# A change to a kernel

A Trainium2 kernel in raw Bass. Each change is traced through the code before it is run; then its result is given, and at the end why.

## The inputs

The reference program's inputs, by name, type and shape:

~~~text
x: float32 [16, 256, 256]
ctx_1024: float32 [16, 120, 256]
g_xattn: float32 [1]
g_ffn: float32 [1]
L0_xattn_pe: float32 [512, 64]
L0_xattn_W_in: float32 [256, 256]
L0_xattn_b_in: float32 [256]
L0_xattn_g_ln: float32 [256]
L0_xattn_beta_ln: float32 [256]
L0_xattn_Wp1: float32 [64, 320]
L0_xattn_bp1: float32 [320]
L0_xattn_Wp2: float32 [320, 256]
L0_xattn_bp2: float32 [256]
L0_xattn_a: float32 [1]
L0_xattn_g1: float32 [256]
L0_xattn_be1: float32 [256]
L0_xattn_W1a: float32 [256, 512]
L0_xattn_b1a: float32 [512]
L0_xattn_W1b: float32 [512, 256]
L0_xattn_b1b: float32 [256]
L0_xattn_g2: float32 [256]
L0_xattn_be2: float32 [256]
L0_xattn_W2a: float32 [256, 512]
L0_xattn_b2a: float32 [512]
L0_xattn_W2b: float32 [512, 256]
L0_xattn_b2b: float32 [256]
L0_ffn_Wm: float32 [256, 256]
L0_ffn_bm: float32 [256]
L0_ffn_expert_emb: float32 [32, 16]
L0_ffn_W1: float32 [16, 32, 128]
L0_ffn_b1: float32 [16, 128]
L0_ffn_W2: float32 [16, 128, 32]
L0_ffn_b2: float32 [16, 32]
L0_ffn_Wo: float32 [256, 256]
L0_ffn_bo: float32 [256]
~~~

## The kernel

This version passes the check below. Parts that the changes do not touch are left out, as marked.

~~~python
import itertools
from contextlib import ExitStack
import numpy as np
import concourse.bass as bass
from concourse import mybir
ALU = mybir.AluOpType
ACT = mybir.ActivationFunctionType
AX = mybir.AxisListType
F32 = mybir.dt.float32
F16 = mybir.dt.float16
NB = 8
NC = 32
CH = 8
L = 316
K2 = 60
SL = CH * 256
TR = 5
SC = 64.0
EPS = 1e-5
# ... lines 20 to 22 left out
C_G1, C_BE1, C_B1A, C_G2, C_BE2, C_B2A, C_BM = 0, 2, 4, 8, 10, 12, 16
C_BP1, C_BP2, C_A, C_GX, C_GF, C_B2 = 18, 21, 23, 24, 25, 26
# ... lines 25 to 59 stand in the diff
            out += [("head", s - 2, g) for g in range(2)]
# ... lines 61 to 76 left out
def flamingo_kernel(nc, xd, ctxT, peT, wp1, wp2, win, w1a, w1b, w2a, w2b, wm, wo,
                    ew1, ew2, eb, cols, rows, ident, ramp, tvec, ones, out):
    with ExitStack() as ctx:
        def sb(name, cols_, dt=F32):
            return ctx.enter_context(nc.sbuf_tensor(name, [128, cols_], dt))
        def sem(name):
            return ctx.enter_context(nc.semaphore(name))
        XR = sb("XR", 8192)
        DC = sb("DC", 8192)
        RA = sb("RA", 16384)
        WK = sb("WK", 11264)
        W1 = {h: sb("W1" + h, 2048, F16) for h in "hl"}
        W2 = {h: sb("W2" + h, 2048, F16) for h in "hl"}
        WM = {h: sb("WM" + h, 512, F16) for h in "hl"}
        WO = {h: sb("WO" + h, 512, F16) for h in "hl"}
        EB = {h: sb("EB" + h, 64, F16) for h in "hl"}
# ... lines 93 to 99 stand in the diff
        RMP = sb("RMP", 512)
        SM = sb("SM", 512)
        PT = ctx.enter_context(nc.psum_tensor("PT", [128, 1024], F32))
        PA = ctx.enter_context(nc.psum_tensor("PA", [128, 2048], F32))
# ... lines 104 to 110 stand in the diff
        wnd = RA[:, 3648:4160]
# ... lines 112 to 124 stand in the diff
               for j, h in enumerate("hl")} for i in range(2)]
        XF = [WK[:, 5120 + 512 * k:5632 + 512 * k] for k in range(2)]
        S = {h: WK[:, 6144 + 1024 * j:6144 + 1024 * j + 1024].bitcast(F16) for j, h in enumerate("hl")}
        SF = [WK[:, 8192 + 512 * i:8192 + 512 * i + 512] for i in range(4)]
        SMX = WK[:, 10240:11264]
# ... lines 130 to 135 stand in the diff
        RX, RQ, RF = SXA[:, 512:1024], SXB[:, 0:512], SXB[:, 512:1024]
# ... lines 137 to 141 left out
        PR = [WK[:, 7168:7680], WK[:, 7680:8192], DC[:, 4608:5120]]
        AC = [WK[:, 8192 + 512 * i:8192 + 512 * i + 512] for i in range(2)]
        CM = {h: WK[:, 9216 + 512 * j:9216 + 512 * j + 512].bitcast(F16) for j, h in enumerate("hl")}
        OB = [DC[:, 1024 * i + 512:1024 * i + 1024] for i in range(2)]
        PRE = [PA[:, 0:1024], PA[:, 1024:2048], PT[:, :]]
        pt_list = transposer_uses()
# ... lines 148 to 155 stand in the diff
            return PB[:, 512 * i:512 * i + 512]
        def row(i):
            return RZ[:, 256 * i:256 * i + 256]
# ... lines 159 to 162 left out
        def heads_of(b):
            return {h: WSP[:, 1024 * b + 512 * j:1024 * b + 512 * j + 512].bitcast(F16) for j, h in enumerate("hl")}
        def iteration(n):
# ... lines 166 to 172 stand in the diff
        s_out = [sem(f"s_out{u}") for u in range(2)]
        p_hid, p_tap, p_ctx, p_turn, p_l1, p_l2 = (sem("p_" + n) for n in ("hid", "tap", "ctx", "turn", "l1", "l2"))
        p_conv, p_flip, p_head, p_lg, p_wt = (sem("p_" + n) for n in ("conv", "flip", "head", "lg", "wt"))
# ... lines 176 to 195 stand in the diff
        def xt_freed(t):
# ... lines 197 to 210 left out
        def sync_program(sp):
# ... lines 212 to 214 left out
            def load_T(c):
                if c < TR:
                    sp.wait_ge(s_wp, 64)
                else:
                    sp.wait_ge(p_conv, c - TR + 1)
                for a in range(2):
                    for i in range(2):
                        src = bass.AP(tensor=wpd, offset=(2 * a + i) * 256 * L + c * CH * L, ap=[[1, K2], [L, CH], [1, 256]])
                        sp.dma_start(slot(c)[a * K2:(a + 1) * K2, i * SL:(i + 1) * SL].rearrange("p (d n) -> p d n", n=256),
                                     src).then_inc(l_T[c % TR], 16)
# ... lines 225 to 231 left out
            sp.dma_start(RA[0:64, 1344:1600], wp2[256:320, :]).then_inc(l_h2, 16)
            sp.dma_start(RA[:, 1600:2112], tvec).then_inc(l_h2, 16)
# ... lines 234 to 254 stand in the diff
            sp.dma_start(XR[:, 4096:4608], by_part(wm)).then_inc(l_w2, 16)
# ... lines 256 to 286 stand in the diff
                sp.wait_ge(g_hlo, 2 * b + 2)
# ... lines 288 to 307 left out
        def tensor_program(pe):
            def take_pt(*use):
                i = pt_at[use]
                if i >= 2:
                    pe.wait_ge(*pt_freed(*pt_list[i - 2]))
                return pt(*use)
# ... lines 314 to 332 left out
            def context(p):
# ... lines 334 to 339 left out
                for b in range(4):
                    bb = 4 * p + b
                    for k in range(2):
                        a = pe.matmul(PA[0:120, 512 * q0 + 256 * b:512 * q0 + 256 * b + 256],
                                      DC[:, 1920 * k + 120 * bb:1920 * k + 120 * bb + 120],
# ... lines 345 to 353 stand in the diff
            def layer1(j, t, w):
                pe.wait_ge(a_hi, 2 * t + 2)
                pe.wait_ge(g_lo, 2 * t + 2)
# ... lines 357 to 404 stand in the diff
            def heads(b):
                t = turn3(b)
# ... lines 407 to 409 left out
                for g in range(2):
                    bank = take_pt("head", b, g)
# ... lines 412 to 432 left out
            taps(0)
# ... lines 434 to 470 stand in the diff
                    if s == 2:
# ... lines 472 to 476 left out
                if s >= 2:
                    if s == 2:
                        pe.wait_ge(v_eb, 1)
# ... lines 480 to 486 stand in the diff
                b, g, e = iteration(n)
# ... lines 488 to 493 left out
                if k == 0:
                    pe.wait_ge(l_one, 16)
                    pe.wait_ge(l_w3, 32)
                    pe.wait_ge(a_ew, 2)
# ... lines 498 to 505 stand in the diff
                hb = HB[n % NH]
# ... lines 507 to 513 left out
            def finish(b, t):
# ... lines 515 to 518 left out
                                  start=(i == 0), stop=(i == 5))
# ... lines 520 to 531 stand in the diff
            heads(7)
# ... lines 533 to 547 left out
            for t in range(4):
                finish(NB - 1, t)
        def vector_program(ve):
# ... lines 551 to 557 stand in the diff
                for t in range(4):
                    a = ve.bn_stats(sm[:, 6 * t:6 * t + 6], src[:, 256 * t:256 * t + 256])
                a.then_inc(v_st, 1)
            def norm_aggr(i):
                sm, mv, rs = place(i)
                ve.wait_ge(v_st, i + 1)
                for t in range(4):
                    a = ve.bn_aggr(mv[:, 2 * t:2 * t + 2], sm[:, 6 * t:6 * t + 6])
                a.then_inc(v_ag, 1)
            def norm_eps(i):
# ... lines 568 to 610 stand in the diff
                elif step == 1:
                    norm_aggr(i)
                elif step == 2:
                    norm_eps(i)
                else:
# ... lines 616 to 622 stand in the diff
                elif step == 1:
                    norm_aggr(i)
# ... lines 625 to 638 left out
            def context(p):
# ... lines 640 to 646 left out
                for b in range(4):
                    bb = 4 * p + b
# ... lines 649 to 675 stand in the diff
                    ve.wait_ge(v_w2l, 2)
                elif b == 4:
# ... lines 678 to 682 left out
                ve.scalar_tensor_tensor(out=XR[:, 1024 * b:1024 * b + 1024], in0=PB[:, :], scalar=1.0 / SC,
                                        in1=XN0[b % 3], op0=ALU.mult, op1=ALU.add).then_inc(v_out, 1)
# ... lines 685 to 691 stand in the diff
                ve.wait_ge(l_x[1][b % 2], 16 * (b // 2 + 1))
                ve.scalar_tensor_tensor(out=xs, in0=XR[:, 1024 * b:1024 * b + 1024], scalar=GX, in1=xs,
# ... lines 694 to 711 left out
            def route(b, i):
# ... lines 713 to 756 left out
                else:
                    ve.wait_ge(v_rt, v + 13)
                    if b:
# ... lines 760 to 788 stand in the diff
                a = ve.bn_aggr(zmv[0:120, 2 * bb:2 * bb + 2], zst[0:120, 6 * bb:6 * bb + 6])
# ... lines 790 to 797 stand in the diff
            for bb in range(8, 16):
# ... lines 799 to 827 stand in the diff
                        ve.wait_ge(a_w2h, u + 1)
                        split_lo(XR[:, 2048 + c0:2048 + c1], W2["h"][:, c0:c1], W2["l"][:, c0:c1], v_w2l)
                if s == 4:
                    ve.wait_ge(a_wm, 1)
                    split_lo(XR[:, 4096:4608], WM["h"][:, :], WM["l"][:, :], v_wm)
                    ve.wait_ge(a_wo, 1)
                    split_lo(XR[:, 4608:5120], WO["h"][:, :], WO["l"][:, :], v_wo)
                if s == 5:
                    ve.wait_ge(a_eb, 1)
                    split_lo(XR[:, 7680:7744], EB["h"][:, :], EB["l"][:, :], v_eb)
                    ve.wait_ge(a_ew, 1)
# ... lines 839 to 853 stand in the diff
# ... lines 854 to 939 left out
        def scalar_program(ac):
            def split_hi(w, hi, done):
                ac.activation(hi, w, ACT.Copy, scale=SC).then_inc(done, 1)
            def turn(t, gcol, bcol):
                for k in range(2):
                    bank = pt("turn", t, k)
                    aff = dict(func=ACT.Copy) if gcol is None else dict(func=ACT.Identity, scale=col(gcol + k), bias=col(bcol + k))
                    ac.wait_ge(p_turn, 2 * t + k + 1)
                    if k == 0 and t >= 2:
                        ac.wait_ge(*xt_freed(t - 2))
                    ac.activation(XT[t % 2]["h"][:, 512 * k:512 * k + 512], bank, **aff).then_inc(a_hi, 1)
                    if t:
                        ac.wait_ge(g_lo, 2 * t + k - 1)
                    ac.activation(XF[k], bank, **aff).then_inc(a_turn, 1)
            def layer1(j, bcol):
                for n in range(4):
# ... lines 956 to 960 left out
                    if j:
                        ac.wait_ge(g_slo, 4 * j + n - 3)
# ... lines 963 to 976 stand in the diff
                    bank = pt("head", b, g)
# ... lines 978 to 1004 left out
# ... lines 1005 to 1010 stand in the diff
            ac.wait_ge(v_znm, 1)
            for bb in range(8):
# ... lines 1013 to 1040 stand in the diff
                    split_hi(XR[:, 4096:4608], WM["h"][:, :], a_wm)
                    split_hi(XR[:, 4608:5120], WO["h"][:, :], a_wo)
# ... lines 1043 to 1056 stand in the diff
# ... lines 1057 to 1080 left out
            for n in range(N + 1):
# ... lines 1082 to 1087 left out
                if n + 1 < N:
                    gelu(2 * n + 2)
# ... lines 1090 to 1098 stand in the diff
                    po_.wait_ge(a_turn, 2 * t + k + 1)
                    po_.tensor_tensor(lo, XF[k], hi, ALU.subtract).then_inc(g_lo, 1)
            def layer1_lo(j):
                for n in range(4):
                    sh, sl = (S[h][:, 512 * n:512 * n + 512] for h in "hl")
                    po_.wait_ge(a_silu, 4 * j + n + 1)
                    po_.tensor_tensor(sl, SF[n], sh, ALU.subtract).then_inc(g_slo, 1)
# ... lines 1106 to 1114 stand in the diff
                    po_.wait_ge(a_head, 2 * b + g + 1)
                    po_.tensor_tensor(ht["l"][:, 512 * g:512 * g + 512], SF[2 + g], ht["h"][:, 512 * g:512 * g + 512],
                                      ALU.subtract).then_inc(g_hlo, 1)
# ... lines 1118 to 1124 stand in the diff
            po_.memset(BR[:, :], 0.0).then_inc(g_zero, 1)
            po_.memset(ON[:, :], 1.0).then_inc(g_one, 1)
# ... lines 1127 to 1170 stand in the diff
                if n == 2:
                    po_.wait_ge(l_bo, 16)
                    po_.wait_ge(a_tanh, 1)
                    po_.tensor_scalar(RB[:, :], RB[:, :], GF, None, ALU.mult).then_inc(g_bo, 1)
                if n < N and n % 32 in (14, 18, 22, 26):
# ... lines 1176 to 1182 stand in the diff
# ... lines 1183 to 1188 left out
                    if e == 15:
                        hi, lo = (CM[h][:, 512 * g:512 * g + 512] for h in "hl")
# ... lines 1191 to 1208 left out
def kernel(**inputs):
# ... lines 1210 to 1213 left out
    X, F = "L0_xattn_", "L0_ffn_"
# ... lines 1215 to 1221 left out
    one = lambda v: np.broadcast_to(v.reshape(1, 1), (128, 1))
# ... lines 1223 to 1226 left out
    rows = np.broadcast_to(np.concatenate([
        a[X + "b_in"], a[X + "g_ln"], a[X + "beta_ln"], a[X + "b1b"], a[X + "b2b"], a[F + "bo"]])[None, :],
        (128, 6 * 256))
# ... lines 1230 to 1232 left out
    ew1 = np.concatenate([np.tile(a[F + "W1"].transpose(1, 0, 2).reshape(32, 2048), (3, 1)),
                          np.tile(a[F + "b1"].reshape(1, 2048), (2, 1))])
# ... lines 1235 to 1246 left out
    for name, v in ins:
        v = np.ascontiguousarray(v)
        arrays[f"in_{name}"] = v
        args.append(nc.dram_tensor(f"in_{name}", v.shape, _mybir.dt.from_np(v.dtype), kind="ExternalInput").ap())
# ... lines 1251 to 1254 left out
~~~

## The check

Each version is built for the chip and then run in the instruction-level simulator with its race detector on. The run must end, and the outputs must be finite and agree with the reference within bounds. A version can fail by a data race, a semaphore race, a deadlock, NaN or inf, wrong values, a read of memory that it has not written, or a refusal by the build. The simulator fills memory that was never written with NaN and refuses most reads of bytes that still belong to an earlier tile. The race detector takes semaphore waits and drains, with what follows from them, as order. Queue order serves between TensorE's matmuls and transposes, except in the row-tile case below; on another engine it does not order a compute instruction's write after an earlier compute instruction's read, whatever the distance. It also counts as data races, when nothing orders them, two engines on one PSUM bank and 32-partition quadrant, reads included; two matmuls from different row tiles of one tiling mode into one bank and quadrant; and two Pool instructions in which different Q7 cores both read or both write the same 16 partitions, the cores being counted from each operand's start partition. A wait on an engine's compute instruction covers its earlier compute instructions. Most reads of SBUF or PSUM bytes last written under another tensor's name are refused, padding included.

## Change 1, to the kernel above

~~~diff
--- before.py
+++ after.py
@@ -25,35 +25,19 @@
 C_N = 42
 R_BIN, R_GLN, R_BLN, R_B1B, R_B2B, R_BO = range(6)
 THREE = ("hh", "hl", "lh")
-UPTO = {1: (0, 0, 0), 2: (0, 1, 3), 3: (4, 6, 7), 4: (8, 10, 11), 5: (12, 14, 15), 6: (16, 18, 19), 7: (20, 22, 24),
-        8: (25, 32, 32)}
+UPTO = {2: 5, 3: 9, 4: 13, 5: 17, 6: 21, 7: 25, 8: 32}
 WT_AT = {10: 5, 25: 6, 41: 7}
 LG_AT = 26
 def turn2(b):
     return 8 if b == 0 else 7 + 2 * b
 def turn3(b):
     return 10 + 2 * b if b < 7 else 23
-def norm2(b):
-    return 16 if b == 0 else 15 + 2 * b
-def norm3(b):
-    return 18 + 2 * b if b < 7 else 31
-def between(s, i):
-    lo = UPTO[s][i - 1] if i else (UPTO[s - 1][2] if s > 1 else 0)
-    return range(lo, UPTO[s][i])
+def chunks(s):
+    return range(UPTO.get(s - 1, 0), UPTO.get(s, 0))
 def transposer_uses():
-    out = [("turn", 0, k) for k in range(2)]
-    for s in range(1, NB + 1):
-        if s < NB:
-            out += [("turn", s, k) for k in range(2)]
-        for c in (c for i in range(3) for c in between(s, i)):
-            out.append(("conv", c, 0))
-            if c:
-                out.append(("flip", c - 1, 0))
-    out.append(("flip", NC - 1, 0))
-    out += [("turn", turn2(0), k) for k in range(2)]
+    out = [("conv", NC - 1, 0), ("flip", NC - 1, 0)]
     for s in range(NB):
-        if s:
-            out += [("turn", turn2(s), k) for k in range(2)]
+        out += [("turn", turn2(s), k) for k in range(2)]
         if s >= 4:
             out.append(("wt", s - 4, 0))
         if s >= 2:
@@ -93,7 +77,7 @@
         EW1 = sb("EW1", 2048, F16)
         EW2 = sb("EW2", 512)
         CV = sb("CV", C_N)
-        BR = sb("BR", 256, F16)
+        BR = sb("BR", 512, F16)
         RB = sb("RB", 256)
         ON = sb("ON", 128, F16)
         ID = sb("ID", 128)
@@ -104,7 +88,7 @@
         PB = ctx.enter_context(nc.psum_tensor("PB", [128, 1024], F32))
         wpd = nc.dram_tensor("wpd", [2, 2, 256 * L], F16, kind="Internal")
         RZ = W2["l"][:, 0:1536].bitcast(F32)
-        RVS = WK[0:33, 10240:10496]
+        RVS = WK[0:33, 10240:10752]
         GX, GF, GXS, GFS = SM[:, 2:3], SM[:, 3:4], SM[:, 4:5], SM[:, 5:6]
         XS = [WK[:, 1024 * i:1024 * i + 1024] for i in range(2)]
         hid = RA[:, 2112:3648]
@@ -112,13 +96,12 @@
         whf = RA[:, 4160:6688].rearrange("p (k a n) -> p k a n", k=2, a=2)[:, :, :, 0:L]
         whs = {h: RA[:, 6688 + 632 * i:6688 + 632 * (i + 1)].bitcast(F16).rearrange("p (k a n) -> p k a n", k=2, a=2)
                for i, h in enumerate("hl")}
-        ZH = RA[:, 10240:12288].bitcast(F16).rearrange("p (d b) -> p d b", b=16)
-        ZL = RA[:, 12288:14336].bitcast(F16).rearrange("p (d b) -> p d b", b=16)
+        ZH = RA[:, 10240:12288].bitcast(F16).rearrange("p (b d) -> p b d", b=16)
+        ZL = RA[:, 12288:14336].bitcast(F16).rearrange("p (b d) -> p b d", b=16)
         zf = DC[:, 3840:7936]
         zst, zmv = SM[:, 16:112], SM[:, 112:144]
         zr, nm = SM[:, 144:160], SM[:, 304:320]
         zf3 = zf[0:120].rearrange("p (b n) -> p b n", b=16)
-        zfd = zf[0:120].rearrange("p (b n) -> p n b", b=16)
         XN0 = [RA[:, 14336:15360], RA[:, 15360:16384], WK[:, 10240:11264]]
         XN = WK[:, 2048:3072]
         XT = [{h: WK[:, 3072 + 1024 * i + 512 * j:3072 + 1024 * i + 512 * j + 512].bitcast(F16)
@@ -130,6 +113,7 @@
         CO = [RMP, EW2]
         WSP = DC
         DC4 = DC[:, :].rearrange("p (b h d) -> p h d b", b=16, h=2)
+        CS, CF = PT[:, 0:512], PT[:, 512:1024]
         TS = RA[:, :].bitcast(F16).rearrange("p (h n) -> p h n", h=8)
         SXA = W1["h"][:, :].bitcast(F32)
         SXB = W1["l"][:, :].bitcast(F32)
@@ -148,8 +132,10 @@
         pt_at = {u: i for i, u in enumerate(pt_list)}
         po_list = output_uses()
         po_at = {u: i for i, u in enumerate(po_list)}
-        def pt(*use):
-            i = pt_at[use] % 2
+        def pt(kind, i, k):
+            if kind == "turn" and i < NB:
+                return PA[:, 512 * k:512 * k + 512]
+            i = pt_at[kind, i, k] % 2
             return PT[:, 512 * i:512 * i + 512]
         def po(*use):
             i = po_at[use] % 2
@@ -166,7 +152,7 @@
             return n // 32, n // 16 % 2, n % 16
         l_x = [[sem(f"l_x{k}{i}") for i in range(2)] for k in range(2)]
         l_h, l_cv, l_w1a, l_h2, l_id, l_z = (sem("l_" + n) for n in ("h", "cv", "w1a", "h2", "id", "z"))
-        l_rv, l_rb, l_w1, l_w2, l_w3, l_one, l_bo = (sem("l_" + n) for n in ("rv", "rb", "w1", "w2", "w3", "one", "bo"))
+        l_rv, l_w1, l_w2, l_w3, l_one, l_bo = (sem("l_" + n) for n in ("rv", "w1", "w2", "w3", "one", "bo"))
         s_wp = sem("s_wp")
         l_T = [sem(f"l_T{i}") for i in range(TR)]
         s_ts = [sem(f"s_ts{b}") for b in range(NB)]
@@ -176,20 +162,20 @@
         p_up, p_down, p_fin = (sem("p_" + n) for n in ("up", "down", "fin"))
         a_tanh, a_w1h, a_hid, a_ea, a_wnd, a_br = (sem("a_" + n) for n in ("tanh", "w1h", "hid", "ea", "wnd", "br"))
         a_zn, a_zh, a_w2h, a_wm, a_wo, a_eb, a_ew = (sem("a_" + n) for n in ("zn", "zh", "w2h", "wm", "wo", "eb", "ew"))
-        a_hi, a_turn, a_silu, a_conv, a_hh, a_head = (sem("a_" + n) for n in ("hi", "turn", "silu", "conv", "hh", "head"))
+        a_hi, a_turn, a_silu, a_co, a_hh, a_head = (sem("a_" + n) for n in ("hi", "turn", "silu", "co", "hh", "head"))
         a_exp, a_wt, a_gelu = (sem("a_" + n) for n in ("exp", "wt", "gelu"))
         v_gs, v_w1l, v_ea, v_tap, v_whs, v_ctx = (sem("v_" + n) for n in ("gs", "w1l", "ea", "tap", "whs", "ctx"))
         v_zst, v_zag, v_zep, v_znm, v_zn, v_zgb = (sem("v_" + n) for n in ("zst", "zag", "zep", "znm", "zn", "zgb"))
-        v_zl, v_co = sem("v_zl"), sem("v_co")
+        v_zl, v_dc, v_x0, v_cs = (sem("v_" + n) for n in ("zl", "dc", "x0", "cs"))
         v_rv, v_br, v_w2l, v_wm, v_wo, v_eb, v_ew = (sem("v_" + n) for n in ("rv", "br", "w2l", "wm", "wo", "eb", "ew"))
         v_st, v_ag, v_ep, v_nm = (sem("v_" + n) for n in ("st", "ag", "ep", "nm"))
         v_out, v_gate, v_sum, v_max, v_rd, v_rt = (sem("v_" + n) for n in ("out", "gate", "sum", "max", "rd", "rt"))
         v_sh, v_mul, v_cm, v_fin = (sem("v_" + n) for n in ("sh", "mul", "cm", "fin"))
         g_half, g_zero, g_one, g_zpow, g_pow = (sem("g_" + n) for n in ("half", "zero", "one", "zpow", "pow"))
-        g_lo, g_slo, g_xb, g_gate, g_hlo = (sem("g_" + n) for n in ("lo", "slo", "xb", "gate", "hlo"))
+        g_lo, g_slo, g_gate, g_hlo = (sem("g_" + n) for n in ("lo", "slo", "gate", "hlo"))
         g_bo, g_xo, g_ac, g_cm = (sem("g_" + n) for n in ("bo", "xo", "ac", "cm"))
         def pt_freed(kind, i, k):
-            return {"turn": (a_turn, 2 * i + k + 1), "conv": (v_co, i + 1), "flip": (a_conv, i + 1),
+            return {"turn": (a_turn, 2 * i + k + 1), "conv": (a_co, i + 1), "flip": (v_dc, i + 1),
                     "head": (a_head, 2 * i + k + 1), "wt": (a_wt, i + 1)}[kind]
         def po_freed(kind, i):
             return {"down": (v_mul, i + 1), "fin": (v_fin, i + 1), "wt": (a_wt, i + 1), "lg": (v_rd, i + 1)}[kind]
@@ -234,21 +220,21 @@
             sp.dma_start(DC[:, 0:3840], ctxT).then_inc(l_z, 16)
             sp.dma_start(XR[:, 7168:7680], by_part(win)).then_inc(l_z, 16)
             sp.dma_start(RZ[:, :], rows[:, 0:768]).then_inc(l_z, 16)
+            sp.dma_start(RVS, rows[0:33, 768:1280]).then_inc(l_rv, 16)
             sp.dma_start(XR[:, 0:1024], by_part(w1a)).then_inc(l_w1a, 16)
             sp.dma_start(ID[:, :], ident).then_inc(l_id, 16)
             load_x(0, 1)
-            sp.dma_start(RB[:, :], rows[:, 768:1024]).then_inc(l_rb, 16)
             sp.dma_start(XR[:, 1024:2048], by_part(w1b)).then_inc(l_w1, 16)
-            sp.dma_start(RVS, rows[0:33, 1024:1280]).then_inc(l_rv, 16)
             for i, h in enumerate("hl"):
                 sp.wait_ge(v_whs, i + 1)
                 for a in range(2):
                     sp.dma_start(wpd.ap()[a, i, :].rearrange("(k p n) -> p k n", k=2, n=L),
                                  whs[h][:, :, a, :]).then_inc(s_wp, 16)
+            sp.wait_ge(v_x0, 1)
             load_x(0, 2)
             for c in range(TR):
                 load_T(c)
-            sp.wait_ge(v_nm, 3)
+            sp.wait_ge(v_x0, 2)
             load_x(0, 3)
             sp.dma_start(XR[:, 2048:3072], by_part(w2a)).then_inc(l_w2, 16)
             sp.dma_start(XR[:, 3072:4096], by_part(w2b)).then_inc(l_w2, 16)
@@ -256,31 +242,24 @@
             sp.dma_start(XR[:, 4608:5120], by_part(wo)).then_inc(l_w2, 16)
             sp.dma_start(XR[0:98, 5120:7168], ew1).then_inc(l_w2, 16)
             sp.dma_start(XR[:, 7680:7744], eb).then_inc(l_w2, 16)
+            sp.dma_start(RB[:, :], rows[:, 1280:1536]).then_inc(l_bo, 16)
             for s in range(2, NB + 1):
-                for c in between(s, 0):
-                    if c + TR < NC:
-                        load_T(c + TR)
                 if 2 <= s < NB - 2:
-                    sp.wait_ge(v_nm, 2 * s + 1)
+                    sp.wait_ge(v_x0, s + 1)
                     load_x(0, s + 2)
-                for c in between(s, 1):
+                for c in chunks(s):
                     if c + TR < NC:
                         load_T(c + TR)
                 if s == NB - 1:
                     for b in range(2):
-                        sp.wait_ge(v_nm, 2 * (6 + b) + 1)
+                        sp.wait_ge(v_x0, 7 + b)
                         load_x(1, b)
-                for c in between(s, 2):
-                    if c + TR < NC:
-                        load_T(c + TR)
             sp.wait_ge(p_conv, NC)
             sp.wait_ge(v_out, NB)
             sp.dma_start(TS[96:98, :, :], ones.rearrange("p (h n) -> p h n", h=8)).then_inc(l_one, 16)
             sp.wait_ge(p_flip, NC)
             sp.dma_start(EW2[:, :], ew2).then_inc(l_w3, 16)
             sp.dma_start(RMP[:, :], ramp).then_inc(l_w3, 16)
-            sp.wait_ge(g_xb, NB)
-            sp.dma_start(RB[:, :], rows[:, 1280:1536]).then_inc(l_bo, 16)
             def spread_heads(b):
                 ht = heads_of(b)
                 sp.wait_ge(a_hh, 2 * b + 2)
@@ -345,9 +324,13 @@
                                       XR[:, 7168 + 256 * k:7168 + 256 * k + 256], start=(k == 0), stop=(k == 1))
                 a.then_inc(p_ctx, 1)
             def turn(t, src):
-                pe.wait_ge(l_id, 16)
                 for k in range(2):
-                    bank = take_pt("turn", t, k)
+                    if t >= NB:
+                        bank = take_pt("turn", t, k)
+                    else:
+                        bank = pt("turn", t, k)
+                        if t:
+                            pe.wait_ge(a_silu, 4 * (t - 1) + k + 1)
                     for i in range(4):
                         a = pe.transpose(bank[:, 128 * i:128 * i + 128], src[:, 256 * i + 128 * k:256 * i + 128 * k + 128], ID[:, :])
                     a.then_inc(p_turn, 1)
@@ -357,48 +340,47 @@
                 xt = XT[t % 2]
                 for n in range(4):
                     pa = PA[:, 512 * n:512 * n + 512]
-                    if j:
+                    if j and (n > 1 or j >= NB):
                         pe.wait_ge(a_silu, 4 * (j - 1) + n + 1)
-                    else:
-                        pe.wait_ge(v_ctx, 4)
                     for i, (k, (a, b)) in enumerate((k, ab) for k in range(2) for ab in THREE):
                         m = pe.matmul(pa, w[a][:, 512 * k + 128 * n:512 * k + 128 * n + 128], xt[b][:, 512 * k:512 * k + 512],
                                       start=(i == 0), stop=(i == 5))
                     m.then_inc(p_l1, 1)
-            def layer2(j, w, biased):
+            def layer2(j, w):
                 pe.wait_ge(g_slo, 4 * j + 4)
                 for t in range(4):
                     o = PB[:, 256 * t:256 * t + 256]
-                    if biased:
-                        pe.matmul(o, ON[0:33, :], BR[0:33, :], start=True, stop=False)
+                    pe.matmul(o, ON[0:33, :], BR[0:33, 256 * (j // NB):256 * (j // NB) + 256], start=True, stop=False)
                     for i, (k, (a, b)) in enumerate((k, ab) for k in range(4) for ab in THREE):
                         m = pe.matmul(o, S[b][:, 512 * k + 128 * t:512 * k + 128 * t + 128],
                                       w[a][:, 1024 + 256 * k:1024 + 256 * k + 256],
-                                      start=(i == 0 and not biased), stop=(i == 11))
+                                      start=False, stop=(i == 11))
                 m.then_inc(p_l2, 1)
             def conv(c):
                 s = slot(c)
-                bank = take_pt("conv", c, 0)
+                if c:
+                    pe.wait_ge(a_co, c)
                 pe.wait_ge(l_T[c % TR], 64 * (c // TR + 1))
-                if c in (0, NC // 2):
-                    pe.wait_ge(v_zl, 2 * c // NC + 1)
+                if c % 8 == 0:
+                    pe.wait_ge(v_zl, c // 8 + 1)
                 for i in range(2):
                     for j, (ti, zz) in enumerate(((0, ZH), (0, ZL), (1, ZH))):
                         for q in range(4):
                             d = 4 * i + q
-                            m = pe.matmul(bank[32 * q:32 * q + 16, 256 * i:256 * i + 256], zz[0:120, CH * c + d, :],
+                            m = pe.matmul(CS[32 * q:32 * q + 16, 256 * i:256 * i + 256], zz[0:120, :, CH * c + d],
                                           s[0:120, ti * SL + 256 * d:ti * SL + 256 * d + 256], start=(j == 0), stop=(j == 2))
                 m.then_inc(p_conv, 1)
             def flip(c):
-                bank = take_pt("flip", c, 0)
-                pe.wait_ge(v_co, c + 1)
+                if c:
+                    pe.wait_ge(v_dc, c)
+                pe.wait_ge(a_co, c + 1)
                 for h in range(2):
                     for i in range(2):
-                        m = pe.transpose(bank[:, 256 * h + 128 * i:256 * h + 128 * i + 128],
+                        m = pe.transpose(CF[:, 256 * h + 128 * i:256 * h + 128 * i + 128],
                                          CO[c % 2][:, 256 * i + 128 * h:256 * i + 128 * h + 128], ID[:, :])
                 m.then_inc(p_flip, 1)
-            def convs(s, i):
-                for c in between(s, i):
+            def convs(s):
+                for c in chunks(s):
                     conv(c)
                     if c:
                         flip(c - 1)
@@ -434,37 +416,36 @@
             taps(1)
             for p in range(4):
                 context(p)
-            pe.wait_ge(v_nm, 2)
+            pe.wait_ge(v_nm, 1)
+            pe.wait_ge(v_ctx, 4)
+            pe.wait_ge(l_id, 16)
             turn(0, XN)
             pe.wait_ge(v_w1l, 1)
             layer1(0, 0, W1)
             for s in range(1, NB + 1):
                 if s < NB:
-                    pe.wait_ge(v_nm, 2 * s + 2)
+                    pe.wait_ge(v_nm, s + 1)
                     turn(s, XN)
-                convs(s, 0)
                 if s == 1:
                     pe.wait_ge(v_w1l, 2)
                     pe.wait_ge(v_tap, 2)
+                    pe.wait_ge(v_br, 1)
+                    pe.wait_ge(g_one, 1)
                 else:
                     pe.wait_ge(v_out, s - 1)
-                layer2(s - 1, W1, False)
-                convs(s, 1)
+                layer2(s - 1, W1)
+                convs(s)
                 if s < NB:
                     layer1(s, s, W1)
-                convs(s, 2)
             flip(NC - 1)
             for s in range(NB):
-                pe.wait_ge(v_nm, norm2(s) + 1)
+                pe.wait_ge(v_nm, turn2(s) + 1)
                 turn(turn2(s), XN)
                 if s >= 1:
-                    if s == 1:
-                        pe.wait_ge(v_br, 1)
-                        pe.wait_ge(g_one, 1)
                     pe.wait_ge(v_out, 8 + s - 1)
                     if s >= 3:
                         pe.wait_ge(v_rd, s - 2)
-                    layer2(8 + s - 1, W2, True)
+                    layer2(8 + s - 1, W2)
                 if s >= 4:
                     weights_turned(s - 4, take_pt("wt", s - 4, 0))
                 if s >= 2:
@@ -480,7 +461,7 @@
                     pe.wait_ge(v_out, 8 + s)
                     logits(s - 2, PB[:, 0:512])
                 if s >= 1:
-                    pe.wait_ge(v_nm, norm3(s - 1) + 1)
+                    pe.wait_ge(v_nm, turn3(s - 1) + 1)
                     turn(turn3(s - 1), WSP[:, 1024 * (s - 1):1024 * s])
             def up(k):
                 n, p = divmod(k, 2)
@@ -498,8 +479,10 @@
                     pe.wait_ge(a_silu, 64)
                 for q in range(2):
                     h = 4 * g + 2 * p + q
-                    m = pe.matmul(PRE[k % 3][:, 512 * q:512 * q + 512], EW1[0:98, 128 * e:128 * e + 128],
-                                  TS[0:98, h, 512 * b:512 * b + 512], start=True, stop=True)
+                    for j in range(4):
+                        m = pe.matmul(PRE[k % 3][32 * j:32 * j + 32, 512 * q:512 * q + 512],
+                                      EW1[0:98, 128 * e + 32 * j:128 * e + 32 * j + 32],
+                                      TS[0:98, h, 512 * b:512 * b + 512], start=True, stop=True)
                 m.then_inc(p_up, 1)
             def down(n):
                 b, g, e = iteration(n)
@@ -520,12 +503,12 @@
                 m.then_inc(p_fin, 1)
             pe.wait_ge(v_out, 15)
             pe.wait_ge(v_rd, 6)
-            layer2(15, W2, True)
+            layer2(15, W2)
             weights_turned(4, take_pt("wt", 4, 0))
             heads(6)
             up(0)
             up(1)
-            pe.wait_ge(v_nm, norm3(7) + 1)
+            pe.wait_ge(v_nm, turn3(7) + 1)
             turn(23, WSP[:, 7168:8192])
             pe.wait_ge(v_out, 16)
             logits(6, PB[:, 0:512])
@@ -551,7 +534,7 @@
             def split_lo(w, hi, lo, done):
                 ve.scalar_tensor_tensor(out=lo, in0=w, scalar=SC, in1=hi, op0=ALU.mult, op1=ALU.subtract).then_inc(done, 1)
             def place(i):
-                o = 160 + 36 * (i % 4)
+                o = 160 + 48 * (i % 3)
                 return SM[:, o:o + 24], SM[:, o + 24:o + 32], SM[:, o + 32:o + 36]
             def norm_stats(i, src):
                 sm, mv, rs = place(i)
@@ -568,43 +551,37 @@
                 sm, mv, rs = place(i)
                 ve.wait_ge(v_ag, i + 1)
                 ve.tensor_scalar(rs, mv[:, 1:8:2], EPS, None, ALU.add).then_inc(v_ep, 1)
+            def apply(src, dst, mv, rs, done):
+                for t in range(4):
+                    a = ve.tensor_scalar(dst[:, 256 * t:256 * t + 256], src[:, 256 * t:256 * t + 256],
+                                         mv[:, 2 * t:2 * t + 1], rs[:, t:t + 1], ALU.subtract, ALU.mult)
+                a.then_inc(done, 1)
             def norm_apply(i, src, dst):
                 sm, mv, rs = place(i)
                 ve.wait_ge(g_pow, i + 1)
-                for t in range(4):
-                    a = ve.tensor_scalar(dst[:, 256 * t:256 * t + 256], src[:, 256 * t:256 * t + 256],
-                                         mv[:, 2 * t:2 * t + 1], rs[:, t:t + 1], ALU.subtract, ALU.mult)
-                a.then_inc(v_nm, 1)
-            def first_norm(b, step):
-                i, src, dst = 2 * b, XS[b % 2], XN0[b % 3]
-                if step == 0:
-                    ve.wait_ge(l_x[0][b % 2], 16 * (b // 2 + 1))
-                    norm_stats(i, src)
-                elif step == 1:
-                    norm_aggr(i)
-                elif step == 2:
-                    norm_eps(i)
-                else:
-                    if b >= 3:
-                        ve.wait_ge(v_out, b - 2)
-                    elif b == 2:
-                        ve.wait_ge(v_br, 1)
-                    norm_apply(i, src, dst)
-            def second_norm(b, step):
-                i, src = 2 * b + 1, XN0[b % 3]
-                if step == 0:
-                    ve.wait_ge(v_nm, i)
-                    norm_stats(i, src)
-                elif step == 1:
-                    norm_aggr(i)
-                elif step == 2:
-                    norm_eps(i)
-                else:
-                    if b:
-                        ve.wait_ge(p_turn, 2 * b)
-                    norm_apply(i, src, XN)
+                apply(src, dst, mv, rs, v_nm)
+            def first_norm(b):
+                o = 160 + 48 * (b % 3)
+                mv, rs = SM[:, o + 24:o + 32], SM[:, o + 32:o + 40]
+                ve.wait_ge(l_x[0][b % 2], 16 * (b // 2 + 1))
+                norm_stats(b, XS[b % 2])
+                norm_aggr(b)
+                ve.wait_ge(v_ag, b + 1)
+                ve.tensor_scalar(rs[:, 0:4], mv[:, 1:8:2], EPS, None, ALU.add)
+                ve.tensor_scalar(rs[:, 4:8], mv[:, 1:8:2], 1.0 + EPS, EPS * EPS, ALU.mult, ALU.add).then_inc(v_ep, 1)
+            def normed_twice(b):
+                o = 160 + 48 * (b % 3)
+                ve.wait_ge(g_pow, b + 1)
+                if b:
+                    ve.wait_ge(p_turn, 2 * b)
+                apply(XS[b % 2], XN, SM[:, o + 24:o + 32], SM[:, o + 36:o + 40], v_nm)
+            def normed_once(b):
+                o = 160 + 48 * (b % 3)
+                if b == 2:
+                    ve.wait_ge(v_br, 1)
+                apply(XS[b % 2], XN0[b % 3], SM[:, o + 24:o + 32], SM[:, o + 32:o + 36], v_x0)
             def gated_norm(b, step):
-                i, src = norm2(b), XR[:, 1024 * b:1024 * b + 1024]
+                i, src = turn2(b), XR[:, 1024 * b:1024 * b + 1024]
                 if step == 0:
                     ve.wait_ge(*gated(b))
                     norm_stats(i, src)
@@ -616,7 +593,7 @@
                     ve.wait_ge(p_turn, 2 * turn2(b - 1) + 2 if b else 16)
                     norm_apply(i, src, XN)
             def third_norm(b, step):
-                i, src = norm3(b), XR[:, 1024 * b:1024 * b + 1024]
+                i, src = turn3(b), XR[:, 1024 * b:1024 * b + 1024]
                 if step == 0:
                     ve.wait_ge(v_out, 9 + b)
                     norm_stats(i, src)
@@ -649,27 +626,31 @@
                     a = ve.bn_stats(zst[0:120, 6 * bb:6 * bb + 6], zf[0:120, 256 * bb:256 * bb + 256])
                 a.then_inc(v_zst, 1)
             def context_affine(u):
-                c0, c1 = 128 * u, 128 * u + 128
+                c0, c1 = 64 * u, 64 * u + 64
                 for n, (i, o) in enumerate(((R_GLN, ALU.mult), (R_BLN, ALU.add))):
                     if n:
                         ve.wait_ge(v_zgb, 2 * u + 1)
                     ve.tensor_tensor(zf3[:, :, c0:c1], zf3[:, :, c0:c1],
-                                     row(i)[0:120, c0:c1].unsqueeze(1).broadcast_to([120, 16, 128]), o).then_inc(v_zgb, 1)
+                                     row(i)[0:120, c0:c1].unsqueeze(1).broadcast_to([120, 16, 64]), o).then_inc(v_zgb, 1)
             def context_lo(u):
-                c0, c1 = 128 * u, 128 * u + 128
+                c0, c1 = 64 * u, 64 * u + 64
                 ve.wait_ge(a_zh, u + 1)
-                ve.tensor_tensor(ZL[0:120, c0:c1], zfd[:, c0:c1], ZH[0:120, c0:c1], ALU.subtract).then_inc(v_zl, 1)
+                ve.tensor_tensor(ZL[0:120, :, c0:c1], zf3[:, :, c0:c1], ZH[0:120, :, c0:c1], ALU.subtract).then_inc(v_zl, 1)
             def conv_out(c):
-                ve.wait_ge(p_conv, c + 1)
-                if c >= 2:
-                    ve.wait_ge(p_flip, c - 1)
-                ve.tensor_copy(CO[c % 2][:, :], pt("conv", c, 0)).then_inc(v_co, 1)
-            def convs_out(s, i):
-                for c in between(s, i):
-                    conv_out(c)
+                ve.wait_ge(p_flip, c + 1)
+                if c == 0:
+                    ve.wait_ge(v_zl, 4)
+                ve.tensor_scalar(DC4[:, :, CH * c:CH * c + CH, :],
+                                 CF.rearrange("p (h d b) -> p h d b", h=2, b=32)[:, :, :, 0:16],
+                                 1.0 / SC, None, ALU.mult).then_inc(v_dc, 1)
+            def convs_out(s):
+                for c in chunks(s):
+                    if c:
+                        conv_out(c - 1)
             def first_out(b):
                 ve.wait_ge(p_l2, b + 1)
-                ve.wait_ge(g_xb, b + 1)
+                if b == 0:
+                    ve.wait_ge(v_x0, b + 1)
                 if b in (0, 1):
                     ve.wait_ge(v_w1l, 2)
                 elif b in (2, 3):
@@ -685,7 +666,7 @@
             def gate(b):
                 xr = XR[:, 1024 * b:1024 * b + 1024]
                 ve.wait_ge(v_out, b + 1)
-                ve.wait_ge(a_conv, NC)
+                ve.wait_ge(v_dc, NC)
                 ve.tensor_tensor(xr, xr, DC[:, 1024 * b:1024 * b + 1024], ALU.mult).then_inc(v_gate, 1)
             def second_sum(b):
                 xs = XS[b % 2]
@@ -760,29 +741,28 @@
                         ve.wait_ge(p_wt, b)
                     m = ve.tensor_tensor(WH, RX, RF, ALU.mult)
                 m.then_inc(v_rt, 1)
+            ve.memset(CS, 0.0).then_inc(v_cs, 1)
             ve.wait_ge(a_tanh, 1)
             ve.tensor_scalar(SM[:, 4:6], SM[:, 2:4], 1.0 / SC, None, ALU.mult).then_inc(v_gs, 1)
-            for i in range(4):
-                first_norm(0, i)
+            first_norm(0)
             ve.wait_ge(a_ea, 1)
             ve.tensor_scalar(SM[:, 1:2], SM[:, 0:1], -1.0, None, ALU.mult).then_inc(v_ea, 1)
-            for i in range(2):
-                second_norm(0, i)
+            normed_twice(0)
             taps(0)
             taps(1)
             ve.wait_ge(v_tap, 2)
             ve.tensor_scalar(whs["h"], whf, SC, None, ALU.mult).then_inc(v_whs, 1)
             ve.wait_ge(v_whs, 1)
             split_lo(whf, whs["h"], whs["l"], v_whs)
-            second_norm(0, 2)
             context(0)
-            second_norm(0, 3)
-            first_norm(1, 0)
+            ve.wait_ge(l_rv, 16)
+            ve.tensor_scalar(RVS, RVS, SC, None, ALU.mult).then_inc(v_rv, 1)
+            normed_once(0)
             context(1)
-            first_norm(1, 1)
-            first_norm(1, 2)
+            ve.wait_ge(a_w1h, 1)
+            split_lo(XR[:, 0:1024], W1["h"][:, 0:1024], W1["l"][:, 0:1024], v_w1l)
             context(2)
-            first_norm(1, 3)
+            first_norm(1)
             context(3)
             ve.wait_ge(v_zst, 4)
             for bb in range(16):
@@ -790,8 +770,8 @@
             a.then_inc(v_zag, 1)
             ve.wait_ge(v_zag, 1)
             ve.tensor_scalar(zr[0:120], zmv[0:120, 1:32:2], EPS, None, ALU.add).then_inc(v_zep, 1)
-            ve.wait_ge(a_w1h, 1)
-            split_lo(XR[:, 0:1024], W1["h"][:, 0:1024], W1["l"][:, 0:1024], v_w1l)
+            ve.wait_ge(a_br, 1)
+            ve.tensor_tensor(BR[32:33, :], RVS[32:33, :], BR[32:33, :], ALU.subtract).then_inc(v_br, 1)
             ve.wait_ge(g_zpow, 1)
             ve.scalar_tensor_tensor(out=nm[0:120], in0=zmv[0:120, 0:32:2], scalar=-1.0, in1=zr[0:120],
                                     op0=ALU.mult, op1=ALU.mult).then_inc(v_znm, 1)
@@ -799,29 +779,25 @@
                 a = ve.tensor_scalar(zf[0:120, 256 * bb:256 * bb + 256], zf[0:120, 256 * bb:256 * bb + 256],
                                      zmv[0:120, 2 * bb:2 * bb + 1], zr[0:120, bb:bb + 1], ALU.subtract, ALU.mult)
             a.then_inc(v_zn, 1)
-            for i in range(3):
-                second_norm(1, i)
+            normed_twice(1)
             ve.wait_ge(a_zn, 1)
             ve.wait_ge(v_zn, 1)
             context_affine(0)
-            second_norm(1, 3)
+            context_affine(1)
+            context_lo(0)
             ve.wait_ge(a_w1h, 2)
             split_lo(XR[:, 1024:2048], W1["h"][:, 1024:2048], W1["l"][:, 1024:2048], v_w1l)
-            context_affine(1)
-            context_lo(0)
+            context_affine(2)
             context_lo(1)
-            ve.wait_ge(l_rv, 16)
-            ve.tensor_scalar(RVS, RVS, SC, None, ALU.mult).then_inc(v_rv, 1)
-            for i in range(3):
-                first_norm(2, i)
-            ve.wait_ge(a_br, 1)
-            ve.tensor_tensor(BR[32:33, :], RVS[32:33, :], BR[32:33, :], ALU.subtract).then_inc(v_br, 1)
-            first_norm(2, 3)
+            context_affine(3)
+            context_lo(2)
+            context_lo(3)
+            normed_once(1)
+            first_norm(2)
             first_out(0)
-            for i in range(4):
-                second_norm(2, i)
+            normed_twice(2)
+            normed_once(2)
             for s in range(2, NB + 1):
-                convs_out(s, 0)
                 if s == 3:
                     for u in range(2):
                         c0, c1 = 1024 * u, 1024 * u + 1024
@@ -839,15 +815,14 @@
                     for p0, p1 in ((32, 64), (96, 98)):
                         split_lo(XR[p0:p1, 5120:7168], EW1[p0:p1, :], EW1[p0:p1, :], v_ew)
                 if s + 1 < NB:
-                    for i in range(4):
-                        first_norm(s + 1, i)
-                    second_norm(s + 1, 0)
+                    first_norm(s + 1)
                 first_out(s - 1)
                 if s + 1 < NB:
-                    for i in range(1, 4):
-                        second_norm(s + 1, i)
-                convs_out(s, 1)
-                convs_out(s, 2)
+                    normed_twice(s + 1)
+                convs_out(s)
+                if s + 1 < NB:
+                    normed_once(s + 1)
+            conv_out(NC - 1)
             gate(0)
             gate(1)
             for i in range(4):
@@ -963,14 +938,11 @@
                     if j >= 10 and n >= 2:
                         ac.wait_ge(g_hlo, 2 * (j - 10) + n - 1)
                     ac.activation(SF[n], pa, ACT.Silu, scale=1.0 / SC, bias=col(bcol + n)).then_inc(a_silu, 1)
-            def conv(c):
-                bank = pt("flip", c, 0)
-                ac.wait_ge(p_flip, c + 1)
-                for h in range(2):
-                    a = ac.activation(DC4[:, h, CH * c:CH * c + CH, :],
-                                      bank[:, 256 * h:256 * h + 256].rearrange("p (d b) -> p d b", b=32)[:, :, 0:16],
-                                      ACT.Copy, scale=1.0 / SC)
-                a.then_inc(a_conv, 1)
+            def conv_sums(c):
+                ac.wait_ge(p_conv, c + 1)
+                if c >= 2:
+                    ac.wait_ge(p_flip, c - 1)
+                ac.activation(CO[c % 2][:, :], CS, ACT.Copy).then_inc(a_co, 1)
             def heads(b):
                 ht = heads_of(b)
                 for g in range(2):
@@ -1005,6 +977,10 @@
             ac.activation(wnd, RA[:, 1600:2112], ACT.Exp, scale=SM[:, 1:2]).then_inc(a_wnd, 1)
             ac.wait_ge(l_w1a, 16)
             split_hi(XR[:, 0:1024], W1["h"][:, 0:1024], a_w1h)
+            ac.wait_ge(v_rv, 1)
+            ac.wait_ge(g_zero, 2)
+            ac.activation(BR[0:1, :], RVS[0:1, :], ACT.Copy)
+            ac.activation(BR[32:33, :], RVS[32:33, :], ACT.Copy).then_inc(a_br, 1)
             ac.wait_ge(l_w1, 16)
             split_hi(XR[:, 1024:2048], W1["h"][:, 1024:2048], a_w1h)
             turn(0, C_G1, C_BE1)
@@ -1013,28 +989,22 @@
                 a = ac.activation(zf[0:120, 256 * bb:256 * bb + 256], zf[0:120, 256 * bb:256 * bb + 256], ACT.Identity,
                                   scale=zr[0:120, bb:bb + 1], bias=nm[0:120, bb:bb + 1])
             a.then_inc(a_zn, 1)
+            def context_hi(u):
+                ac.wait_ge(v_zgb, 2 * u + 2)
+                ac.activation(ZH[0:120, :, 64 * u:64 * u + 64], zf3[:, :, 64 * u:64 * u + 64], ACT.Copy).then_inc(a_zh, 1)
             layer1(0, C_B1A)
-            for u in range(2):
-                ac.wait_ge(v_zgb, 2 * u + 2)
-                ac.activation(ZH[0:120, 128 * u:128 * u + 128], zfd[:, 128 * u:128 * u + 128], ACT.Copy).then_inc(a_zh, 1)
-                if u == 0:
-                    turn(1, C_G1, C_BE1)
+            context_hi(0)
+            context_hi(1)
+            turn(1, C_G1, C_BE1)
+            context_hi(2)
+            context_hi(3)
             layer1(1, C_B1A)
-            ac.wait_ge(v_rv, 1)
-            ac.wait_ge(g_zero, 2)
-            ac.activation(BR[0:1, :], RVS[0:1, :], ACT.Copy)
-            ac.activation(BR[32:33, :], RVS[32:33, :], ACT.Copy).then_inc(a_br, 1)
-            ac.wait_ge(v_zl, 2)
-            def convs(s, i):
-                for c in between(s, i):
-                    if c:
-                        conv(c - 1)
             for s in range(2, NB + 1):
                 if s < NB:
                     turn(s, C_G1, C_BE1)
-                convs(s, 0)
                 if s == 3:
                     ac.wait_ge(l_w2, 96)
+                    ac.wait_ge(v_zl, 4)
                     for u in range(2):
                         split_hi(XR[:, 2048 + 1024 * u:3072 + 1024 * u], W2["h"][:, 1024 * u:1024 * u + 1024], a_w2h)
                 if s == 4:
@@ -1043,14 +1013,13 @@
                 if s == 5:
                     split_hi(XR[:, 7680:7744], EB["h"][:, :], a_eb)
                     split_hi(XR[0:98, 5120:7168], EW1[0:98, :], a_ew)
-                convs(s, 1)
+                for c in chunks(s):
+                    conv_sums(c)
                 if s < NB:
                     layer1(s, C_B1A)
                 if s == 5:
                     ac.wait_ge(*ew_mixed())
                     split_hi(XR[96:97, 5120:7168], EW1[96:97, :], a_ew)
-                convs(s, 2)
-            conv(NC - 1)
             for s in range(NB):
                 turn(turn2(s), C_G2, C_BE2)
                 if s >= 3:
@@ -1090,9 +1059,9 @@
                     gelu(2 * n + 3)
         def pool_program(po_):
             def power(i):
-                o = 160 + 36 * (i % 4) + 32
+                o, n = 160 + 48 * (i % 3) + 32, 8 if i < NB else 4
                 po_.wait_ge(v_ep, i + 1)
-                po_.tensor_tensor(SM[:, o:o + 4], SM[:, o:o + 4], SM[:, 6:7].broadcast_to([128, 4]), ALU.pow).then_inc(g_pow, 1)
+                po_.tensor_tensor(SM[:, o:o + n], SM[:, o:o + n], SM[:, 6:7].broadcast_to([128, n]), ALU.pow).then_inc(g_pow, 1)
             def turn_lo(t):
                 for k in range(2):
                     hi, lo = (XT[t % 2][h][:, 512 * k:512 * k + 512] for h in "hl")
@@ -1106,9 +1075,6 @@
             def add_row(x):
                 x = x.rearrange("p (t n) -> p t n", n=256)
                 return po_.tensor_tensor(x, x, RB[:, :].unsqueeze(1).broadcast_to(list(x.shape)), ALU.add)
-            def first_bias(b):
-                po_.wait_ge(v_nm, 2 * b + 2)
-                add_row(XN0[b % 3]).then_inc(g_xb, 1)
             def heads_lo(b):
                 ht = heads_of(b)
                 for g in range(2):
@@ -1118,7 +1084,7 @@
             def gate(b):
                 xr = XR[:, 1024 * b:1024 * b + 1024]
                 po_.wait_ge(v_out, b + 1)
-                po_.wait_ge(a_conv, NC)
+                po_.wait_ge(v_dc, NC)
                 po_.tensor_tensor(xr, xr, DC[:, 1024 * b:1024 * b + 1024], ALU.mult).then_inc(g_gate, 1)
             po_.memset(SM[:, 6:7], -0.5).then_inc(g_half, 1)
             po_.memset(whf, 0.0).then_inc(g_zero, 1)
@@ -1127,44 +1093,34 @@
             po_.wait_ge(g_half, 1)
             power(0)
             power(1)
-            power(2)
             po_.wait_ge(v_zep, 1)
             po_.tensor_tensor(zr[0:120], zr[0:120], SM[0:120, 6:7].broadcast_to([120, 16]), ALU.pow).then_inc(g_zpow, 1)
             turn_lo(0)
-            power(3)
             layer1_lo(0)
-            po_.wait_ge(l_rb, 16)
-            first_bias(0)
             turn_lo(1)
-            power(4)
             layer1_lo(1)
-            first_bias(1)
-            power(5)
-            first_bias(2)
+            power(2)
             for s in range(2, NB):
                 turn_lo(s)
                 if s + 1 < NB:
-                    power(2 * s + 2)
-                    power(2 * s + 3)
+                    power(s + 1)
                 layer1_lo(s)
-                if s + 1 < NB:
-                    first_bias(s + 1)
-            power(norm2(0))
+            power(turn2(0))
             for s in range(NB):
                 turn_lo(turn2(s))
                 if s >= 2:
                     heads_lo(s - 2)
                 if s >= 1:
-                    power(norm3(s - 1))
+                    power(turn3(s - 1))
                 if s + 1 < NB:
-                    power(norm2(s + 1))
+                    power(turn2(s + 1))
                 layer1_lo(8 + s)
                 if s + 2 < NB:
                     gate(s + 2)
                 if s >= 1:
                     turn_lo(turn3(s - 1))
             heads_lo(6)
-            power(norm3(7))
+            power(turn3(7))
             turn_lo(23)
             heads_lo(7)
             for n in range(N + 1):
@@ -1176,7 +1132,7 @@
                     b, t = n // 32, (n % 32 - 14) // 4
                     if n == 14:
                         po_.wait_ge(g_bo, 1)
-                        po_.wait_ge(v_nm, 32)
+                        po_.wait_ge(v_nm, 24)
                     add_row(XR[:, 1024 * b + 256 * t:1024 * b + 256 * t + 256]).then_inc(g_xo, 1)
                 if n >= 1:
                     m = n - 1
~~~

### Trace

1. Hunks in order.
- UPTO and `chunks(s)` replace `between`. `norm2`/`norm3` go. The PT list starts with `("conv",31)`, `("flip",31)`.
- BR grows to 512 columns, RVS to 512. ZH/ZL become b-major; CS and CF are the two PT banks.
- `pt()` sends turns t<8 to PA banks 0 and 1.
- Semaphores: `l_rb`, `v_co`, `a_conv`, `g_xb` go; `a_co`, `v_dc`, `v_x0`, `v_cs` come.
- SP: RVS loads early, x loads wait on `v_x0`, RB loads only b_o.
- PE: `turn`, `layer1`, biased `layer2`, `conv`, `flip` and the wait thresholds change; `up` becomes four 32-column matmuls.
- VectorE: three norm slots of 48 columns, `normed_twice`, `normed_once`, CS memset, quarter-width affine, `conv_out` writes DC.
- ScalarE: `conv_sums`, BR moved earlier, `context_hi`. Pool: `power` over 8 columns, no first_bias.

2. Schedule. `chunks(1)` is empty, `chunks(2)`=0..4, `chunks(3)`=5..8, `chunks(8)`=25..31. That is 32 chunks once each. VectorE does `conv_out(c - 1)` for each nonzero c, then `conv_out(NC - 1)`; PE does `flip(c-1)`, then `flip(NC - 1)`. The counts agree.

3. PT banks after the convs. List entry 0 is conv 31 (bank 0 = CS) and entry 1 is flip 31 (bank 1 = CF). `take_pt("turn",8,0)` is entry 2 and waits `a_co` 32; entry 3 waits `v_dc` 32. Previously 80 entries came before turn 8, also even, so later bank parity is unchanged.

4. CS. PE writes partitions 32q..32q+15 only, while `ac.activation(CO[c % 2][:, :], CS, ACT.Copy)` reads all 128. Are the other rows written? `ve.memset(CS, 0.0)` writes them. Nothing waits on `v_cs`, but conv(0) waits `v_zl` 1, a later VectorE instruction, which covers the memset; ScalarE then waits `p_conv`. conv(c) waits `a_co` c, so the bank is free. An earlier PE use of CS's bank, ahead of PE's first wait on VectorE, would race with the memset. Layer2(0) keeps its `v_tap` wait for PB, and context uses PA; the hid matmul lines are left out, so their bank is not shown.

5. Accumulation bits. For i=0 each quadrant completes j=0..2 before i=1 starts. The Trainium skill's PSUM page says `first_mm` clears per bank and quadrant, so the q interleave and the reuse of columns 256:512 lose nothing.

6. CF. flip(c) waits `v_dc` c and `a_co` c+1; conv_out(c) waits `p_flip` c+1. CO[c%2] is rewritten by conv_sums(c) after `p_flip` c-1, which is flip(c-2). Column 256h+128i+32q+b has d=4i+q, hence 256h+32d+b, which matches `"p (h d b)"` with b=32. Output shape [128,2,8,16] equals input shape, three free dims each, fp32 from one PSUM input: legal.

7. DC overwritten while zf is live? conv_out(0) waits `v_zl` 4. context_lo(3) waited `a_zh` 4, so the ScalarE reads are done, and context already waited on its matmuls. Later chunks write disjoint d. Both gates wait `v_dc` 32. Closed.

8. Context quarters. conv(8) reads d 64..71 and waits `v_zl` 2; conv(24) reads 192..199 and waits 4. `zz[0:120, :, CH*c+d]` is [120,16]. `context_affine(u)` waits 2u+1 between its ops, `context_hi(u)` waits 2u+2. RZ is in W2["l"]; its later write waits `a_w2h`, which ScalarE reaches after `ac.wait_ge(v_zl, 4)`.

9. Turns in PA. turn(1,k) waits `a_silu` k+1, so bank k is free. layer1(1) drops the wait for n=0,1 but needs `a_hi` 4 and `g_lo` 4; `g_lo` follows `a_turn`, so both ScalarE reads of the turn bank have ended. Banks 2 and 3 still wait `a_silu`. turn(0) follows `v_ctx` 4. layer1(8) waits again for all n.

10. Norm arithmetic. The first norm gives variance v/(v+e). A second gives (x-m)/sqrt(v+e(v+e)) = (x-m)/sqrt(v(1+e)+e²), which is the `1.0 + EPS, EPS * EPS` line. The first norm has no affine, and the bias was formerly added only after `v_nm`. Pool raises all 8 columns; `v_ep` is on the second VectorE op and covers the first.

11. Slot reuse. Does norm i overwrite mv while norm i-3 is still applying? `norm_aggr` waits `v_st` i+1, and those stats were issued after apply(i-3) in the first phase, so it is covered; sm was released by the `v_ag` wait. Slots span 160..303, nm begins at 304. In the second phase Pool takes powers 8,9,10,11,... in order; VectorE's interleave there is left out, though the printed order keeps about two norms open.

12. XN0. first_out(0) waits `v_x0` 1. For b≥1 it waits `p_l2` b+1; layer2(b) waited `v_out` b, and first_out(b-1) is issued after normed_once(b). For b=7: normed_once(7) ends s=6, first_out(6) runs at s=7, layer2(7) waits `v_out` 7. Covered. Overwriting XN0[0] with b=3: first_norm(3)'s `v_st` wait follows first_out(0). b=2 waits `v_br`, so RVS has been read.

13. XS and XN. load 2 waits `v_x0` 1, load 3 waits 2, load s+2 waits s+1, and load_x(1,b) waits 7+b. Each `v_x0` also covers the preceding normed_twice. XN is rewritten after `p_turn` 2b.

14. BR. Rows 768:1280 are b1b and b2b; `256 * (j // NB)` picks them, scaled by SC. The memset precedes `g_zero` 2, row 0 and row 32 high precede `a_br`, and PE waits `v_br` and `g_one`. The two VectorE inputs both start at partition 32. RB gets rows 1280:1536, `l_bo` 16.

15. Cycles. Early: ScalarE waits `v_rv` after `a_w1h` 1, and VectorE waits for `a_w1h` 1 and `a_br` only after `v_rv`. Pool power(1) needs first_norm(1), issued before `v_zep`. At s=2: PE turn(2) needs `v_nm` 3, whose power(2) needs layer1_lo(1); PE issued layer1(1) earlier. SP loads T5..T9 on `p_conv` 1..5, then waits `v_x0` 4, which needs flips 0..3, all in chunks(2). At s=3, chunks 5..8 have their slots. At s=7 SP waits `v_x0` 8, set at VectorE s=6; T30 and T31 wait `p_conv` 26 and 27. No cycle.

16. `up`. Four outputs at partitions 0/32/64/96 with K=98 share one row tile, each writing its own quadrant; the last matmul increments `p_up`. The TensorE page states matmuls complete in program order. Pool's `v_nm` 24 matches 8+16 applies.

17. Space in bytes: 176128 (XR, DC, RA, WK) + 20736 (W1 to EB) + 13224 (EW1 to SM) = 210088, below about 208 KiB.

18. Nothing found fails. The riskiest new access is the whole-bank read of CS, closed by conv(0)'s `v_zl` wait behind the memset. What remains is the unprinted hid bank and the second-phase interleave over three slots. The forecast is a pass.

Verdict before the run: it passes the check (chance of passing: 82 in 100).

### Result

The version passed the check. It also gave the right result on a Trainium2 chip.

## Why change 1 passed

A near version read memory that it had not written, or went out of bounds:

~~~text
RuntimeError: Attempt to read data for psum tensor PT (id: 1) accessed memory that's partially uninitialized
~~~

From that version to this one:

~~~diff
--- before.py
+++ after.py
@@ -167,5 +167,5 @@
         v_gs, v_w1l, v_ea, v_tap, v_whs, v_ctx = (sem("v_" + n) for n in ("gs", "w1l", "ea", "tap", "whs", "ctx"))
         v_zst, v_zag, v_zep, v_znm, v_zn, v_zgb = (sem("v_" + n) for n in ("zst", "zag", "zep", "znm", "zn", "zgb"))
-        v_zl, v_dc, v_x0 = sem("v_zl"), sem("v_dc"), sem("v_x0")
+        v_zl, v_dc, v_x0, v_cs = (sem("v_" + n) for n in ("zl", "dc", "x0", "cs"))
         v_rv, v_br, v_w2l, v_wm, v_wo, v_eb, v_ew = (sem("v_" + n) for n in ("rv", "br", "w2l", "wm", "wo", "eb", "ew"))
         v_st, v_ag, v_ep, v_nm = (sem("v_" + n) for n in ("st", "ag", "ep", "nm"))
@@ -742,4 +742,5 @@
                     m = ve.tensor_tensor(WH, RX, RF, ALU.mult)
                 m.then_inc(v_rt, 1)
+            ve.memset(CS, 0.0).then_inc(v_cs, 1)
             ve.wait_ge(a_tanh, 1)
             ve.tensor_scalar(SM[:, 4:6], SM[:, 2:4], 1.0 / SC, None, ALU.mult).then_inc(v_gs, 1)
@@ -798,15 +799,15 @@
             normed_once(2)
             for s in range(2, NB + 1):
-                if s == 4:
+                if s == 3:
                     for u in range(2):
                         c0, c1 = 1024 * u, 1024 * u + 1024
                         ve.wait_ge(a_w2h, u + 1)
                         split_lo(XR[:, 2048 + c0:2048 + c1], W2["h"][:, c0:c1], W2["l"][:, c0:c1], v_w2l)
-                if s == 5:
+                if s == 4:
                     ve.wait_ge(a_wm, 1)
                     split_lo(XR[:, 4096:4608], WM["h"][:, :], WM["l"][:, :], v_wm)
                     ve.wait_ge(a_wo, 1)
                     split_lo(XR[:, 4608:5120], WO["h"][:, :], WO["l"][:, :], v_wo)
-                if s == 6:
+                if s == 5:
                     ve.wait_ge(a_eb, 1)
                     split_lo(XR[:, 7680:7744], EB["h"][:, :], EB["l"][:, :], v_eb)
@@ -1017,5 +1018,5 @@
                 if s < NB:
                     layer1(s, C_B1A)
-                if s == 6:
+                if s == 5:
                     ac.wait_ge(*ew_mixed())
                     split_hi(XR[96:97, 5120:7168], EW1[96:97, :], a_ew)
~~~

The riskiest new access is ScalarE's `ac.activation(CO[c % 2][:, :], CS, ACT.Copy)`. It reads all 128 partitions of the first PT bank, but `conv` writes only `CS[32 * q:32 * q + 16, ...]`, 16 rows in each 32.

In the kernel before the change, `turn(0)` was first in `pt_list`. It filled both PT banks before any conv, so the idle rows held old finite data. The change sends turns below `NB` to PA, so nothing printed fills those rows before conv 0.

`ve.memset(CS, 0.0).then_inc(v_cs, 1)` supplies them. No printed line waits on `v_cs`; the order comes from conv 0's wait for `v_zl` 1, a later VectorE increment, and then from `p_conv`. Under the check's rule, a wait on an engine's compute instruction covers its earlier compute instructions.

The near version has no memset, and its run stopped on "psum tensor PT" being "partially uninitialized". The message names no instruction; the read is likely `conv_sums(0)`. The deciding rule, that most reads of never-written memory are refused, comes from the check and the message.

The idle rows feed only the columns that `[:, :, :, 0:16]` drops in `conv_out`. With finite filler they do not reach DC.

The trace in hindsight. The forecast was right. Step 4 decided it: it asked who writes the other rows of CS, answered with the memset, and found the order through `v_zl` although nothing waits on `v_cs`. The recounts agree: 80 earlier PT entries, 210088 bytes against about 208 KiB, `v_nm` 24, and T30 and T31 on `p_conv` 26 and 27. Step 4 left the hid matmul's bank open, and step 11 rested on "about two norms open" in a left-out interleave. The simulator pass settles both for the checker; for the chip there is only the right result of its run.

To carry over. When a change moves uses out of a shared PSUM bank, check whether a removed use was what first wrote the partitions that a remaining full-height read takes in, and that any replacement fill is ordered before that read.
